# A change to a kernel

A Trainium2 kernel in raw Bass. Each change is traced through the code before it is run; then its result is given, and at the end why.

## The inputs

The reference program's inputs, by name, type and shape:

~~~text
x: float32 [32, 128, 128]
ctx_1024: float32 [32, 128, 128]
mask_BxS2_bf1: bool [32, 128]
g_xattn: float32 [2]
g_ffn: float32 [2]
L0_xattn_wq: float32 [128, 128]
L0_xattn_bq: float32 [128]
L0_xattn_wk: float32 [128, 128]
L0_xattn_bk: float32 [128]
L0_xattn_wv: float32 [128, 128]
L0_xattn_bv: float32 [128]
L0_xattn_wo: float32 [128, 128]
L0_xattn_bo: float32 [128]
L0_ffn_gate_w: float32 [128, 8]
L0_ffn_gate_b: float32 [8]
L0_ffn_w1: float32 [8, 128, 512]
L0_ffn_b1: float32 [8, 512]
L0_ffn_w2: float32 [8, 512, 128]
L0_ffn_b2: float32 [8, 128]
L1_xattn_Wq: float32 [128, 128]
L1_xattn_bq: float32 [128]
L1_xattn_Wk: float32 [128, 128]
L1_xattn_bk: float32 [128]
L1_xattn_Wv: float32 [128, 128]
L1_xattn_bv: float32 [128]
L1_xattn_Wo: float32 [128, 128]
L1_xattn_bo: float32 [128]
L1_ffn_W1: float32 [8, 128, 512]
L1_ffn_b1: float32 [8, 512]
L1_ffn_W2: float32 [8, 512, 128]
L1_ffn_b2: float32 [8, 128]
L1_ffn_Wr: float32 [128, 8]
L1_ffn_br: float32 [8]
~~~

## The kernel

This version passes the check below. Parts that the changes do not touch are left out, as marked.

~~~python
import numpy as np
from contextlib import ExitStack
import concourse.bass as bass
from concourse import mybir
from concourse.alu_op_type import AluOpType as ALU
class Group:
    def __init__(self, layer, turn, ring):
        self.layer, self.turn, self.ring = layer, turn, ring
    def at(self, k):
        r = self.ring + k
        return Group(self.layer, self.turn + r // 3, r % 3)
    @property
    def g(self):
        return self.turn * 3 + self.ring
    def count(self, n_groups):
        return self.turn * 3 + (self.ring + n_groups * self.layer)
    def laps(self, n_groups):
        return self.turn + self.layer * len(range(self.ring, n_groups, 3))
def wait(eng, sem, value):
    if isinstance(value, int) and value <= 0:
        return
    eng.wait_ge(sem, value)
def alone(eng, sem, value):
    wait(eng, sem, value)
    if not isinstance(value, int):
        eng.nop(nofuse=True)
def flamingo_kernel(nc, x, ctx_1024, mask_BxS2_bf1, g_xattn, g_ffn,
# ... lines 28 to 34 left out
    ACT = mybir.ActivationFunctionType
    AX = mybir.AxisListType.X
    NB, S, DM = x.shape
    H, DK = 16, 8
    GB = 2
    NG = NB // GB
    W = GB * S
    NP = H // 2
    PRODUCTS = [(0, 0), (0, 1), (0, 2), (1, 0), (1, 1), (2, 0)]
    NPR = len(PRODUCTS)
    RUNS = [(0, 3), (3, 2), (5, 1)]
    RP = 2 * NPR * DK
    RS = RP + 3
    RT = RS + 6
    E, F = L0_ffn_w1.shape[0], L0_ffn_w1.shape[2]
    FC = F // 128
    T = 128
    NT = NB * S // T + E - 1
    EPS = 1e-5
    SCALE = float(np.float32(1.0) / np.sqrt(np.float32(DK)))
    FILL = 1e8
# ... lines 56 to 59 left out
    with stack:
        def sb(name, shape, dt=f32):
            return stack.enter_context(nc.sbuf_tensor(name, shape, dt))
        def sem(name):
            return stack.enter_context(nc.semaphore(name))
        def row(ap):
            return ap.rearrange("(a n) -> a n", a=1)
# ... lines 67 to 79 left out
        ident = sb("ident", [128, 128])
# ... lines 81 to 85 left out
        mval = sb("mval", [NB, S])
        mparts = sb("mparts", [NB, 3, S], bf16)
        mres = sb("mres", [NB, S])
        EW = 2 * F + FC + DM
        ex = sb("ex", [128, E, EW])
        b1T = sb("b1T", [128, 2, E * FC])
        b1n = sb("b1n", [E * FC, 2, 128])
# ... lines 93 to 102 left out
        cnt_i = sb("cnt_i", [128, 2, E], i32)
        slot_f, slot = sb("slot_f", [128, NB]), sb("slot", [128, NB], u32)
        past, texp_f, texp = sb("past", [1, NT, E]), sb("texp_f", [1, NT]), sb("texp", [1, NT], i32)
        stg = [sb(f"stg{u}", [128, EW]) for u in range(2)]
        xs = [sb(f"xs{u}", [128, DM]) for u in range(2)]
        xsT = [sb(f"xsT{u}", [128, T]) for u in range(2)]
        hb = [sb(f"hb{u}", [128, FC, T]) for u in range(2)]
        hT = [sb(f"hT{u}", [128, FC, T]) for u in range(2)]
        ys = [sb(f"ys{u}", [128, DM]) for u in range(2)]
# ... lines 112 to 124 left out
        P = sb("P", [128, 2, 512])
# ... lines 126 to 129 left out
        R = sb("R", [128, GB, 128])
# ... lines 131 to 137 left out
        SB = [stack.enter_context(nc.psum_tensor(f"SB{i}", [128, 512], f32)) for i in range(2)]
        ST = [stack.enter_context(nc.psum_tensor(f"ST{i}", [128, 512], f32)) for i in range(2)]
        PV = [stack.enter_context(nc.psum_tensor(f"PV{i}", [128, 512], f32)) for i in range(2)]
        M = [stack.enter_context(nc.psum_tensor(f"M{i}", [128, 512], f32)) for i in range(2)]
        q_dram = nc.dram_tensor("q_parts", [3, 3, 2 * DK, NP * 2 * W], bf16, kind="Internal").ap()
        k_dram = nc.dram_tensor("k_parts", [3, 3, 2 * DK, NP * W], bf16, kind="Internal").ap()
        m_dram = nc.dram_tensor("mask_parts", [3, NB * S], bf16, kind="Internal").ap()
        xs_dram = nc.dram_tensor("tokens_by_expert", [NT * T, DM], f32, kind="Internal").ap()
        ys_dram = nc.dram_tensor("expert_outputs", [NT * T, DM], f32, kind="Internal").ap()
        s_ex, s_b1l, s_b1t, s_b1s, s_xz = (sem(n) for n in (
            "experts_loaded", "b1_loaded", "b1_transposed", "b1_stored", "tokens_zeroed"))
        s_ri, s_rt = sem("route_constants"), sem("route_steps")
        s_rx, s_rc, s_slot = sem("route_exp"), sem("route_counts"), sem("slots_ready")
        s_sc = sem("tokens_scattered")
        s_sg = [sem(f"stage_filled{u}") for u in range(2)]
        s_xl = [sem(f"tile_loaded{u}") for u in range(2)]
        s_ysw = [sem(f"tile_written{u}") for u in range(2)]
        s_ft, s_fte, s_f1, s_fb, s_fg, s_f2, s_fy = (sem(n) for n in (
            "tile_transposed", "tileT_stored", "hidden_done", "hidden_biased", "hidden_gelu", "expert_done", "expert_stored"))
# ... lines 157 to 186 left out
        NXZ = -(-NT * T // 1024)
        expert_ins = [(L0_ffn_w1, L0_ffn_b1, L0_ffn_w2, L0_ffn_b2), (L1_ffn_W1, L1_ffn_b1, L1_ffn_W2, L1_ffn_b2)]
        NXD = 8
        def span(gr_):
            return bass.ds(gr_.g * GB, GB) if not isinstance(gr_.g, int) else slice(gr_.g * GB, gr_.g * GB + GB)
        def one(index):
            return bass.ds(index, 1) if not isinstance(index, int) else slice(index, index + 1)
        def cols(gr_):
            return bass.ds(gr_.g * W, W) if not isinstance(gr_.g, int) else slice(gr_.g * W, gr_.g * W + W)
        def turns(layer, step):
            def parts(g):
                return {"A1": -3 <= g <= NG - 4, "A2": -2 <= g <= NG - 3, "B": -1 <= g <= NG - 2,
                        "C": 0 <= g <= NG - 1, "D": 1 <= g <= NG}
            first, rounds = 2, (NG - 5) // 3
            for g in range(-3, first):
                step(Group(layer, g // 3, g % 3), **parts(g))
            yield rounds, lambda i: [step(Group(layer, i + (first + u) // 3, (first + u) % 3), **parts(first))
                                     for u in range(3)]
            for g in range(first + 3 * rounds, NG + 1):
                step(Group(layer, g // 3, g % 3), **parts(g))
        def tile_rows(i):
            return slice(i * T, i * T + T) if isinstance(i, int) else bass.ds(i * T, T)
        def tile_laps(L, i, u):
            return L * len(range(u, NT, 2)) + (i // 2)
        def experts(eng, L, step):
            for i in range(-2, 2):
                step(L, i, i % 2, T2=True, F1=i >= -1, F2=i >= 0)
            full = (NT - 2) // 2 * 2
            with eng.Fori(1, full // 2) as h:
                for u in range(2):
                    step(L, h * 2 + u, u, T2=True, F1=True, F2=True)
            for i in range(full, NT):
                step(L, i, i % 2, T2=i + 2 < NT, F1=i + 1 < NT, F2=True)
        def attention(eng, layer, step):
            for n, body in turns(layer, step):
                with eng.Fori(0, n) as i:
                    body(i)
        block = stack.enter_context(nc.Block())
        @block.sync
        def _(sp):
# ... lines 227 to 229 left out
            for n in range(NXD):
                k = NB // NXD
                sp.dma_start(x_sb[:, n * k:(n + 1) * k, :], x[n * k:(n + 1) * k].rearrange("b s d -> s b d")).then_inc(s_x, 16)
            sp.dma_start(maskrep[:, :], mask_BxS2_bf1.rearrange("b s -> (b s)").partition_broadcast(128)).then_inc(s_mk, 16)
            sp.dma_start(mask8[:, :], mask_BxS2_bf1).then_inc(s_mk, 16)
            def expert_loads(L):
                w1, b1, w2, b2 = expert_ins[L]
                sp.dma_start(ex[:, :, 0:F], w1.rearrange("e p n -> p e n")).then_inc(s_ex, 16)
                for c in range(FC):
                    sp.dma_start(ex[:, :, F + c * DM:F + (c + 1) * DM],
                                 w2[:, c * 128:(c + 1) * 128, :].rearrange("e p n -> p e n")).then_inc(s_ex, 16)
                sp.dma_start(ex[:, :, 2 * F + FC:EW], b2.partition_broadcast(128)).then_inc(s_ex, 16)
            for L in range(2):
                sp.dma_start(b1n[:, L, :], expert_ins[L][1].rearrange("e (c p) -> (e c) p", p=128)).then_inc(s_b1l, 16)
            expert_loads(0)
# ... lines 245 to 256 left out
            def step(c, A1, A2, B, C, D):
                a, a1 = c.at(2), c.at(3)
                if A1:
                    alone(sp, s_cTp, a1.count(NG) - 2)
                    sp.dma_start(cg[a1.ring][:, :, :], ctx_1024[span(a1)].rearrange("b s d -> s b d")).then_inc(s_c[a1.ring], 16)
                if A2:
                    j, N = a.ring, a.count(NG)
                    alone(sp, s_st, (N - 3) * 8 + 8)
                    if isinstance(a.g, int) and a.g == 0:
                        sp.wait_ge(s_cst, 12)
                        sp.wait_ge(s_kz, 6)
                        sp.wait_ge(s_mpw, 16)
                        sp.wait_ge(s_dz, 48)
                        sp.wait_ge(s_xz, NXZ * 16)
                    alone(sp, s_qs, N + 1)
                    for s in range(2):
                        sp.dma_start(q_dram[j][:, s * DK:(s + 1) * DK, :].rearrange("t d (p s n) -> s (d p) t n", p=NP, s=2)[s],
                                     qp[64 * s:64 * s + 64, :, :]).then_inc(s_qw[j], 16)
                    alone(sp, s_ks, N + 1)
                    sp.dma_start(k_dram[j].rearrange("t r (p n) -> (r p) t n", p=NP), kp[:, :, :]).then_inc(s_kw[j], 16)
                    alone(sp, s_qw[j], (a.laps(NG) + 1) * 32)
                    for n, runs in RUNS:
                        t = PRODUCTS[n][0]
                        sp.dma_start(Qst[j][2 * DK * n:2 * DK * (n + runs)].rearrange("r p s b q -> r (p s b q)"),
                                     q_dram[j, t:t + 1].to_broadcast([runs, 2 * DK, NP * 2 * W])).then_inc(s_qr[j], 16)
                    alone(sp, s_kw[j], (a.laps(NG) + 1) * 16)
                    for n, runs in RUNS:
                        t = PRODUCTS[n][1]
                        sp.dma_start(Kst[j][2 * DK * n:2 * DK * (n + runs)].rearrange("r p b k -> r (p b k)"),
                                     k_dram[j, t:t + runs].rearrange("t r n -> (t r) n")).then_inc(s_kr[j], 16)
                    if a.layer == 1:
                        src = m_dram[:, cols(a)].rearrange("r (o n) -> r o n", o=1).to_broadcast([3, NP, W])
                        sp.dma_start(Kst[j][RP:RS].rearrange("r p b k -> r p (b k)"), src).then_inc(s_kr[j], 16)
            def tile_load(L, i, u):
                alone(sp, s_ft, L * NT + i - 1)
                sp.dma_start(xs[u][:, :], xs_dram[tile_rows(i), :]).then_inc(s_xl[u], 16)
            def tile_store(L, i, u):
                alone(sp, s_fy, L * NT + i + 1)
                sp.dma_start(ys_dram[tile_rows(i), :], ys[u][:, :]).then_inc(s_ysw[u], 16)
            def slot_step(L, i, u, T2, F1, F2):
                if T2:
                    tile_load(L, i + 2, u)
                if F2:
                    tile_store(L, i, u)
            for L in range(1 if stage == 0 else 2):
                attention(sp, L, step)
                if stage == 0:
                    break
                sp.wait_ge(s_sc, (L + 1) * NB * 16)
                experts(sp, L, slot_step)
                if L == 0:
                    for u in range(2):
                        sp.wait_ge(s_sg[u], len(range(u, NT, 2)))
                    expert_loads(1)
            if stage > 0:
                for g in range(NG):
# ... lines 313 to 321 left out
        def k_loads(gr_):
            plain, masked = len(RUNS) * 16, (len(RUNS) + 1) * 16
            if gr_.layer == 0:
                return (gr_.turn + 1) * plain
            return len(range(gr_.ring, NG, 3)) * plain + (gr_.turn + 1) * masked
        @block.gpsimd
        def _(pool):
# ... lines 329 to 342 left out
            def split(src, res, parts, steps, base, done):
                pool.tensor_copy(parts(0), src).then_inc(steps, 1)
                pool.wait_ge(steps, base + 1)
                pool.tensor_tensor(res, src, parts(0), ALU.subtract).then_inc(steps, 1)
                alone(pool, steps, base + 2)
                pool.tensor_copy(parts(1), res).then_inc(steps, 1)
                pool.wait_ge(steps, base + 3)
                pool.tensor_tensor(parts(2), res, parts(1), ALU.subtract).then_inc(done, 1)
            def rests(src, res, parts, rounded, rest, done, N):
                pool.wait_ge(rounded, 2 * N + 1)
                pool.tensor_tensor(res, src, parts[:, 0, :], ALU.subtract).then_inc(rest, 1)
                pool.wait_ge(rounded, 2 * N + 2)
                pool.tensor_tensor(parts[:, 2, :], res, parts[:, 1, :], ALU.subtract).then_inc(done, 1)
            def max_split(gr_, b):
                n = gr_.count(NG) * GB + b
                pool.wait_ge(s_max, gr_.count(NG) * 8 + 4 * b + 4)
                alone(pool, s_mTp, n - 1)
                split(negm[:, b, :, :], nres[:, b, :, :], lambda t: negp[:, b, :, t, :], s_ni, n * 3, s_ns)
            def rstd(stats, mv, ve, rs, s_stat, s_v, s_pw, N):
                alone(pool, s_stat, N + 1)
                pool.tensor_scalar_add(ve[:, :], mv[:, :, 1], EPS).then_inc(s_v, 1)
                pool.wait_ge(s_v, N + 1)
                pool.tensor_tensor(rs[:, :], ve[:, :], half[:, :], ALU.pow).then_inc(s_pw, 1)
            def gather(gr_, indices, N):
                j = gr_.ring
                pool.tensor_copy(ixg[j][:, :], indices).then_inc(s_ix, 1)
                alone(pool, s_ix, N + 1)
                for b in range(GB):
                    pool.indirect_dma_start(
                        out=yg[j][:, b, :], out_offset=None, in_=ys_dram[:, :],
                        in_offset=bass.IndirectOffsetOnAxis(ap=ixg[j][:, b:b + 1], axis=0)).then_inc(s_yg[j], 16)
            def step(c, A1, A2, B, C, D):
                s, a, d, a1 = c.at(1), c.at(2), c.at(-1), c.at(3)
                if A1 and a1.layer == 1:
                    gather(a1, slot[:, span(a1)], a1.g)
                if C:
                    max_split(c, 1)
                if A2:
                    N = a.count(NG)
                    rests(Qf[:, :], qres[:, :], qp, s_qi, s_qt, s_qs, N)
                    rests(Kf[:, :], kres[:, :], kp, s_ki, s_kt, s_ks, N)
                    pool.wait_ge(s_xn, N + 1)
                    pool.tensor_tensor(x_sb[:, span(a), :], x_sb[:, span(a), :],
                                       bor[:, a.layer:a.layer + 1, :].to_broadcast([128, GB, DM]), ALU.add).then_inc(s_xb, 1)
                if D:
                    rstd(st2, mv2, ve2, rs2, s_ag2, s_v2, s_pw2, d.count(NG))
                if B:
                    max_split(s, 0)
                if A1:
                    rstd(st1, mv1, ve1, rs1, s_ag1, s_v1, s_pw1, a1.count(NG))
                if D:
                    pool.wait_ge(s_xn2, d.count(NG) + 1)
                    pool.tensor_copy(xn2[:, span(d), :], xn2g[:, :, :]).then_inc(s_x2k, 1)
# ... lines 396 to 399 left out
            pool.affine_select(out=tri[:, :], in_=tri[:, :], compare_op=ALU.is_gt, fill=0.0, base=0,
                               pattern=[[1, 128]], channel_multiplier=-1).then_inc(s_ri, 1)
            pool.memset(ones[:, :], 1.0).then_inc(s_ri, 1)
            def slot_step(L, i, u, T2, F1, F2):
                if F1:
                    t = i + 1
                    e = pool.value_load(texp[0:1, one(t)], min_val=0, max_val=E - 1)
                    wait(pool, s_fy, L * NT + t - 1)
                    pool.tensor_copy(stg[1 - u][:, :], ex[:, bass.ds(e, 1), :].rearrange("p o n -> p (o n)")
                                     ).then_inc(s_sg[1 - u], 1)
            pool.wait_ge(s_wo_s, 5)
            for L in range(1 if stage == 0 else 2):
                if L == 1:
                    for u in range(2):
                        pool.wait_ge(s_ysw[u], len(range(u, NT, 2)) * 16)
                attention(pool, L, step)
                if stage == 0:
                    break
                pool.wait_ge(s_slot, L + 1)
                pool.wait_ge(s_ex, (L + 1) * 6 * 16)
                pool.wait_ge(s_b1s, L + 2)
                if L == 0:
                    pool.wait_ge(s_xz, NXZ * 16)
                else:
                    for u in range(2):
                        pool.wait_ge(s_xl[u], len(range(u, NT, 2)) * 16)
                for b in range(NB):
                    if b == 0:
                        pool.wait_ge(s_x2k, NG * (L + 1))
                    pool.indirect_dma_start(
                        out=xs_dram[:, :], out_offset=bass.IndirectOffsetOnAxis(ap=slot[:, b:b + 1], axis=0),
                        in_=xn2[:, b, :], in_offset=None).then_inc(s_sc, 16)
                experts(pool, L, slot_step)
            if stage > 0:
                for u in range(2):
                    pool.wait_ge(s_ysw[u], 2 * len(range(u, NT, 2)) * 16)
                for g in range(NG):
                    gr_ = Group(2, g // 3, g % 3)
# ... lines 438 to 441 left out
        def _(act):
            for L in range(2):
                for n in (0, 1):
                    act.dma_start(bnat[2 * L + n:2 * L + n + 1, :], row(bqkvo[L][n])).then_inc(s_bk, 16)
                act.dma_start(bvr[:, L, :], bqkvo[L][2].partition_broadcast(128)).then_inc(s_b, 16)
                act.dma_start(bor[:, L, :], bqkvo[L][3].partition_broadcast(128)).then_inc(s_b, 16)
                act.dma_start(gw[:, L, :], gates[L][0]).then_inc(s_b, 16)
                act.dma_start(gb[:, L, :], gates[L][1].partition_broadcast(128)).then_inc(s_b, 16)
# ... lines 450 to 453 left out
            def first_part(gr_, src, parts, ready, written, each, rounded):
                N = gr_.count(NG)
                act.wait_ge(ready, N + 1)
                if not (isinstance(N, int) and N == 0):
                    before = Group(0, (NG - 1) // 3, (NG - 1) % 3) if isinstance(gr_.g, int) and gr_.g == 0 else gr_.at(-1)
                    act.wait_ge(written[before.ring], (before.laps(NG) + 1) * each)
                act.activation(parts[:, 0, :], src[:, :], ACT.Copy).then_inc(rounded, 1)
            def second_part(gr_, res, parts, rest, rounded):
                act.wait_ge(rest, gr_.count(NG) + 1)
                act.activation(parts[:, 1, :], res[:, :], ACT.Copy).then_inc(rounded, 1)
            def keep_max(gr_, b):
                n = gr_.count(NG) * GB + b
                act.wait_ge(s_mTp, n + 1)
                wait(act, s_md[b], (gr_.count(NG)) * 32)
                act.activation(mT[:, b, :], M[b][0:48, 0:64].bitcast(bf16), ACT.Copy).then_inc(s_mTe, 1)
                act.wait_ge(s_mTe, n + 1)
                for s in range(2):
                    act.dma_start(Qst[gr_.ring][RS + 3 * s:RS + 3 * s + 3, :, s, b, :],
                                  mT[24 * s:24 * s + 24, b, :]).then_inc(s_md[b], 16)
            def step(c, A1, A2, B, C, D):
                s, a, d = c.at(1), c.at(2), c.at(-1)
                for n in range(8):
                    if C:
                        m = c.count(NG) * 8 + n
                        act.wait_ge(s_st, m + 1)
                        wait(act, s_pv, m - 1)
                        act.activation(P[:, n % 2, :], ST[n % 2][:, :], ACT.Exp).then_inc(s_exp, 1)
                    if n == 0 and A2:
                        act.wait_ge(s_xT, a.count(NG) + 1)
                        wait(act, s_q, a.count(NG))
                        act.activation(xT[:, :], M[0][:, 0:W], ACT.Copy).then_inc(s_xTe, 1)
                    if n == 1:
                        if C:
                            keep_max(c, 1)
                        if A2:
                            act.wait_ge(s_q, a.count(NG) + 1)
                            wait(act, s_qs, a.count(NG))
                            act.activation(Qf[:, :], M[0][:, 0:W], ACT.Identity, scale=SCALE,
                                           bias=bcol[:, 2 * a.layer:2 * a.layer + 1]).then_inc(s_qf, 1)
                            first_part(a, Qf, qp, s_qf, s_qw, 32, s_qi)
                    if n == 2 and A2:
                        act.wait_ge(s_cTp, a.count(NG) + 1)
                        wait(act, s_v, a.count(NG))
                        act.activation(cgT[:, :], M[1][:, 0:W], ACT.Copy).then_inc(s_cTe, 1)
                    if n == 2 and A2:
                        second_part(a, qres, qp, s_qt, s_qi)
                    if n == 3 and A2:
                        if a.layer == 0:
                            act.wait_ge(s_k, a.count(NG) + 1)
                            wait(act, s_ks, a.count(NG))
                            act.activation(Kf[:, :], M[0][:, 0:W], ACT.Identity, bias=bcol[:, 1:2]).then_inc(s_kf, 1)
                        first_part(a, Kf, kp, s_kf, s_kw, 16, s_ki)
                    if n == 4 and A2:
                        second_part(a, kres, kp, s_kt, s_ki)
                    if n == 5 and B:
                        keep_max(s, 0)
                    if n == 6 and D:
                        act.wait_ge(s_x2T, d.count(NG) + 1)
                        wait(act, s_lg, d.count(NG))
                        act.activation(x2T[:, :], M[1][:, 0:W], ACT.Copy).then_inc(s_x2Te, 1)
            def slot_step(L, i, u, T2, F1, F2):
                if T2:
                    n = L * NT + i + 2
                    act.wait_ge(s_ft, n + 1)
                    wait(act, s_f1, n - 1)
                    act.activation(xsT[u][:, :], M[u][:, 0:T], ACT.Copy).then_inc(s_fte, 1)
                if F1:
                    n = L * NT + i + 1
                    act.wait_ge(s_fb, n + 1)
                    wait(act, s_f2, n - 1)
                    act.activation(hT[1 - u][:, :, :], hb[1 - u][:, :, :], ACT.Gelu).then_inc(s_fg, 1)
            act.wait_ge(s_wo_s, 5)
            for L in range(1 if stage == 0 else 2):
                attention(act, L, step)
# ... lines 528 to 533 left out
        def _(dve):
# ... lines 535 to 581 left out
            def norm(gr_, b):
                n = gr_.count(NG) * GB + b
                dve.wait_ge(s_pv, gr_.count(NG) * 8 + 4 * b + 4)
                dve.reciprocal(R[:, b, :], PV[b][:, 128:256]).then_inc(s_rec, 1)
                dve.wait_ge(s_rec, n + 1)
                wait(dve, s_wo, n - 1)
                dve.tensor_tensor(cT[:, b, :], PV[b][:, 0:128], R[:, b, :], ALU.mult).then_inc(s_nrm, 1)
            def x_add(gr_, b):
                n = gr_.count(NG) * GB + b
                dve.wait_ge(s_wo, n + 1)
                dve.wait_ge(s_xb, gr_.count(NG) + 1)
                at = one(gr_.g * GB + b)
                dve.tensor_tensor(x_sb[:, at, :], x_sb[:, at, :],
                                  PV[b][:, 256:384].rearrange("p (o n) -> p o n", o=1), ALU.add).then_inc(s_xa, 1)
            def x_update(gr_, layer, N, j):
                dve.wait_ge(s_yg[j], (gr_.turn + 1 + (layer - 1) * len(range(j, NG, 3))) * GB * 16)
                for b in range(GB):
                    at = one(gr_.g * GB + b)
                    dve.scalar_tensor_tensor(x_sb[:, at, :], yg[j][:, b:b + 1, :], gate[:, at], x_sb[:, at, :],
                                             ALU.mult, ALU.add).then_inc(s_xu, 1)
            def stats(gr_, st, mv, s_stat, s_agg, s_used, N):
                alone(dve, s_used, N)
                for b in range(GB):
                    dve.bn_stats(st[:, b, :], x_sb[:, one(gr_.g * GB + b), :].rearrange("p o n -> p (o n)")).then_inc(s_stat, 1)
                for b in range(GB):
                    alone(dve, s_stat, N * GB + b + 1)
                    last = dve.bn_aggr(mv[:, b, :], st[:, b, :])
                last.then_inc(s_agg, 1)
            def normed(gr_, mv, rs, to, done):
                for b in range(GB):
                    last = dve.tensor_scalar(to(b), x_sb[:, one(gr_.g * GB + b), :], mv[:, b, 0:1], rs[:, b:b + 1],
                                             ALU.subtract, ALU.mult)
                last.then_inc(done, 1)
            def step(c, A1, A2, B, C, D):
                s, a, d, a1 = c.at(1), c.at(2), c.at(-1), c.at(3)
                for n in range(8):
# ... lines 618 to 668 left out
                    if n == 7:
                        if C:
                            x_add(c, 0)
                        if D:
                            dve.wait_ge(s_lg, d.count(NG) + 1)
                            dve.tensor_tensor(logits[:, span(d), :], M[0][:, 0:GB * E].rearrange("p (b e) -> p b e", e=E),
                                              gb[:, d.layer:d.layer + 1, :].to_broadcast([128, GB, E]), ALU.add).then_inc(s_lga, 1)
            def route(L):
                R0 = L * 16
                n = [R0]
                def then(ins):
                    n[0] += 1
                    ins.then_inc(s_rt, 1)
                    dve.wait_ge(s_rt, n[0])
                dve.wait_ge(s_b1s, L + 1)
                if L == 1:
                    for u in range(2):
                        dve.wait_ge(s_sg[u], len(range(u, NT, 2)))
                dve.tensor_copy(ex[:, :, 2 * F:2 * F + FC], b1T[:, L, :].rearrange("p (e c) -> p e c", c=FC)).then_inc(s_b1s, 1)
                dve.wait_ge(s_lga, NG * (L + 1))
                every = lambda a: a.rearrange("p (b o) -> p b o", o=1).to_broadcast([128, NB, E])
                by_e = lambda a: a.rearrange("p (e o) -> p e o", o=1).to_broadcast([128, E, NB])
# ... lines 691 to 700 left out
                then(dve.tensor_reduce(cnt[:, :], tot[:, :, :], AX, ALU.add))
                dve.tensor_scalar(cnt_i[:, 0, :], cnt[:, :], float(T - 1), None, ALU.add).then_inc(s_set, 1)
                dve.wait_ge(s_set, L * 5 + 1)
                dve.tensor_scalar(cnt_i[:, 1, :], cnt_i[:, 0, :], T.bit_length() - 1, None, ALU.arith_shift_right).then_inc(s_set, 1)
# ... lines 705 to 719 left out
                assert n[0] == R0 + 16
                dve.tensor_reduce(slot_f[:, :], pos[:, :, :].rearrange("p e b -> p b e"), AX, ALU.add).then_inc(s_sl, 1)
                dve.tensor_tensor(past[:, :, :], t_row[:, :, :],
                                  cumt[0:1, :].rearrange("p (o e) -> p o e", o=1).to_broadcast([1, NT, E]), ALU.is_ge).then_inc(s_sl, 1)
                dve.wait_ge(s_sl, L * 4 + 2)
                dve.tensor_copy(slot[:, :], slot_f[:, :]).then_inc(s_sl, 1)
                dve.tensor_reduce(texp_f[:, :], past[:, :, :], AX, ALU.add).then_inc(s_sl, 1)
                dve.wait_ge(s_sl, L * 4 + 4)
                if L == 1:
                    for u in range(2):
                        dve.wait_ge(s_sg[u], len(range(u, NT, 2)))
                dve.tensor_scalar(texp[:, :], texp_f[:, :], float(E - 1), None, ALU.min).then_inc(s_slot, 1)
                dve.wait_ge(s_rx, L + 1)
                dve.tensor_reduce(gsum[:, :], expd[:, :, :], AX, ALU.add).then_inc(s_gt, 1)
                dve.wait_ge(s_gt, L * 3 + 1)
                dve.reciprocal(gate[:, :], gsum[:, :]).then_inc(s_gt, 1)
                dve.wait_ge(s_gt, L * 3 + 2)
                dve.tensor_scalar(gate[:, :], gate[:, :], tg[:, 2 + L:3 + L], None, ALU.mult).then_inc(s_gt, 1)
                dve.wait_ge(s_gt, L * 3 + 3)
            def slot_step(L, i, u, T2, F1, F2):
                if F1:
                    n = L * NT + i + 1
                    dve.wait_ge(s_f1, n + 1)
                    wait(dve, s_fg, n - 1)
                    dve.tensor_tensor(hb[1 - u][:, :, :], SB[1 - u][:, :].rearrange("p (c t) -> p c t", c=FC),
                                      stg[1 - u][:, 2 * F:2 * F + FC].rearrange("p (c o) -> p c o", o=1).to_broadcast([128, FC, T]),
                                      ALU.add).then_inc(s_fb, 1)
                if F2:
                    n = L * NT + i
                    dve.wait_ge(s_f2, n + 1)
                    before = tile_laps(L, i, u)
                    wait(dve, s_ysw[u], before * 16)
                    dve.tensor_tensor(ys[u][:, :], ST[u][:, 0:DM], stg[u][:, 2 * F + FC:EW], ALU.add).then_inc(s_fy, 1)
            dve.wait_ge(s_ri, 2)
            dve.tensor_copy(e_row[:, :, :], e_int[:, :, :]).then_inc(s_rk, 1)
            dve.tensor_copy(t_row[:, :, :], t_int[:, :, :]).then_inc(s_rk, 1)
            dve.wait_ge(s_b1t, 1)
            dve.tensor_copy(b1T[:, :, :], M[1][:, 0:2 * E * FC].rearrange("p (l n) -> p l n", l=2)).then_inc(s_b1s, 1)
            dve.wait_ge(s_rk, 2)
            for L in range(1 if stage == 0 else 2):
                attention(dve, L, step)
                if stage == 0:
                    break
                route(L)
                experts(dve, L, slot_step)
            if stage > 0:
                for g in range(NG):
                    x_update(Group(2, g // 3, g % 3), 2, NG + g, g % 3)
        @block.tensor
        def _(pe):
            pe.wait_ge(s_id, 3)
            for m in range(8):
                if m == 0:
                    pe.wait_ge(s_w, 8 * 16)
                wait(pe, s_wte, m - 1)
                pe.transpose(M[m % 2][:, 0:128], wnat[:, m, :], ident[:, :]).then_inc(s_wtp, 1)
            pe.wait_ge(s_wte, 8)
            pe.wait_ge(s_bp, 1)
            pe.transpose(M[0][:, 0:4], bperm[:, :], ident[0:4, 0:4]).then_inc(s_bT, 1)
            pe.wait_ge(s_wo_s, 5)
            pe.wait_ge(s_cst, 12)
# ... lines 781 to 799 left out
            def shifted(gr_, n):
                m, b, k = gr_.count(NG) * 8 + n, n // 4, n % 4
                if k == 0:
                    pe.wait_ge(s_md[b], (gr_.count(NG) + 1) * 32)
                wait(pe, s_exp, m - 1)
                for e in range(2):
                    last = pe.matmul(ST[n % 2][:, 256 * e:256 * e + 256], Kst[gr_.ring][0:RT, 2 * k + e, b, :],
                                     Qst[gr_.ring][0:RT, 2 * k + e, :, b, :], start=True, stop=True)
                last.then_inc(s_st, 1)
# ... lines 809 to 822 left out
            def out_proj(gr_, b):
                pe.wait_ge(s_nrm, gr_.count(NG) * GB + b + 1)
                pe.matmul(PV[b][:, 256:384], cT[:, b, :], wT[:, 4 * gr_.layer + 3, :], start=True, stop=True).then_inc(s_wo, 1)
            def max_rows(gr_, b):
                alone(pe, s_ns, gr_.count(NG) * GB + b + 1)
                pe.transpose(M[b][0:48, 0:64].bitcast(bf16), negp[:, b, :, :, :].rearrange("q s t p -> q (s t p)"),
                             identb[:, :]).then_inc(s_mTp, 1)
            def step(c, A1, A2, B, C, D):
                s, a, d = c.at(1), c.at(2), c.at(-1)
                N = a.count(NG)
# ... lines 833 to 898 left out
                            last = pe.matmul(M[0][:, E * b:E * b + E], x2T[:, 128 * b:128 * b + 128], gw[:, d.layer, :],
                                             start=True, stop=True)
                        last.then_inc(s_lg, 1)
            def slot_step(L, i, u, T2, F1, F2):
                if T2:
                    n, t = L * NT + i + 2, i + 2
                    pe.wait_ge(s_xl[u], (tile_laps(L, t, u) + 1) * 16)
                    wait(pe, s_fte, n - 1)
                    pe.transpose(M[u][:, 0:T], xs[u][:, :], ident[:, :]).then_inc(s_ft, 1)
                if F1:
                    n, t = L * NT + i + 1, i + 1
                    pe.wait_ge(s_fte, n + 1)
                    pe.wait_ge(s_sg[1 - u], tile_laps(L, t, 1 - u) + 1)
                    wait(pe, s_fb, n - 1)
                    for c in range(FC):
                        last = pe.matmul(SB[1 - u][:, c * T:(c + 1) * T], stg[1 - u][:, c * 128:(c + 1) * 128], xsT[1 - u][:, :],
                                         start=True, stop=True)
                    last.then_inc(s_f1, 1)
                if F2:
                    n = L * NT + i
                    pe.wait_ge(s_fg, n + 1)
                    wait(pe, s_fy, n - 1)
                    for c in range(FC):
                        last = pe.matmul(ST[u][:, 0:DM], hT[u][:, c, :], stg[u][:, F + c * DM:F + (c + 1) * DM],
                                         start=(c == 0), stop=(c == FC - 1))
                    last.then_inc(s_f2, 1)
            for L in range(1 if stage == 0 else 2):
                attention(pe, L, step)
# ... lines 927 to 932 left out
                pe.matmul(PV[0][:, 256:512], ones[:, 0:128], chosen[:, :, :].rearrange("p b e -> p (b e)"),
                          start=True, stop=True).then_inc(s_rc, 1)
                pe.wait_ge(s_lga, NG * (L + 1))
                pe.wait_ge(s_x2Te, NG * (L + 1))
                experts(pe, L, slot_step)
                if L == 0:
                    pe.wait_ge(s_fy, NT)
                    pe.wait_ge(s_slot, 1)
_INS = ["x", "ctx_1024", "mask_BxS2_bf1", "g_xattn", "g_ffn",
        "L0_xattn_wq", "L0_xattn_bq", "L0_xattn_wk", "L0_xattn_bk", "L0_xattn_wv", "L0_xattn_bv", "L0_xattn_wo",
# ... lines 943 to 945 left out
def kernel(**inputs):
# ... lines 947 to 952 left out
    for name in _INS:
# ... lines 954 to 957 left out
        args.append(nc.dram_tensor(f"in_{name}_dram", a.shape, _mybir.dt.from_np(a.dtype), kind="ExternalInput").ap())
    out = nc.dram_tensor("out_0_dram", inputs["x"].shape, _mybir.dt.float32, kind="ExternalOutput").ap()
# ... lines 960 to 963 left out
~~~

## The check

Each version is built for the chip and then run in the instruction-level simulator with its race detector on. The run must end, and the outputs must be finite and agree with the reference within bounds. A version can fail by a data race, a semaphore race, a deadlock, NaN or inf, wrong values, a read of memory that it has not written, or a refusal by the build. The simulator fills memory that was never written with NaN and refuses most reads of bytes that still belong to an earlier tile. The race detector takes semaphore waits and drains, with what follows from them, as order. Queue order serves between TensorE's matmuls and transposes, except in the row-tile case below; on another engine it does not order a compute instruction's write after an earlier compute instruction's read, whatever the distance. It also counts as data races, when nothing orders them, two engines on one PSUM bank and 32-partition quadrant, reads included; two matmuls from different row tiles of one tiling mode into one bank and quadrant; and two Pool instructions in which different Q7 cores both read or both write the same 16 partitions, the cores being counted from each operand's start partition. A wait on an engine's compute instruction covers its earlier compute instructions. Most reads of SBUF or PSUM bytes last written under another tensor's name are refused, padding included.

## Change 1, to the kernel above

~~~diff
--- before.py
+++ after.py
@@ -3,6 +3,24 @@
 import concourse.bass as bass
 from concourse import mybir
 from concourse.alu_op_type import AluOpType as ALU
+class Tile:
+    def __init__(self, layer, lap, v):
+        self.layer, self.lap, self.v = layer, lap, v
+    def at(self, k):
+        v = self.v + k
+        return Tile(self.layer, self.lap + v // 4, v % 4)
+    @property
+    def i(self):
+        return self.lap * 4 + self.v
+    @property
+    def u(self):
+        return self.v % 2
+    def count(self, n_tiles):
+        return self.lap * 4 + (self.v + n_tiles * self.layer)
+    def laps2(self, n_tiles):
+        return self.lap * 2 + (self.v // 2 + self.layer * len(range(self.u, n_tiles, 2)))
+    def laps4(self, n_tiles):
+        return self.lap + self.layer * len(range(self.v, n_tiles, 4))
 class Group:
     def __init__(self, layer, turn, ring):
         self.layer, self.turn, self.ring = layer, turn, ring
@@ -86,7 +104,8 @@
         mval = sb("mval", [NB, S])
         mparts = sb("mparts", [NB, 3, S], bf16)
         mres = sb("mres", [NB, S])
-        EW = 2 * F + FC + DM
+        B1, B2, W2 = F, F + FC, F + FC + DM
+        EW = W2 + FC * DM
         ex = sb("ex", [128, E, EW])
         b1T = sb("b1T", [128, 2, E * FC])
         b1n = sb("b1n", [E * FC, 2, 128])
@@ -103,8 +122,9 @@
         cnt_i = sb("cnt_i", [128, 2, E], i32)
         slot_f, slot = sb("slot_f", [128, NB]), sb("slot", [128, NB], u32)
         past, texp_f, texp = sb("past", [1, NT, E]), sb("texp_f", [1, NT]), sb("texp", [1, NT], i32)
-        stg = [sb(f"stg{u}", [128, EW]) for u in range(2)]
-        xs = [sb(f"xs{u}", [128, DM]) for u in range(2)]
+        XR = 4
+        stg = [sb(f"stg{v}", [128, W2]) for v in range(XR)]
+        xs = [sb(f"xs{v}", [128, DM]) for v in range(XR)]
         xsT = [sb(f"xsT{u}", [128, T]) for u in range(2)]
         hb = [sb(f"hb{u}", [128, FC, T]) for u in range(2)]
         hT = [sb(f"hT{u}", [128, FC, T]) for u in range(2)]
@@ -149,8 +169,8 @@
         s_ri, s_rt = sem("route_constants"), sem("route_steps")
         s_rx, s_rc, s_slot = sem("route_exp"), sem("route_counts"), sem("slots_ready")
         s_sc = sem("tokens_scattered")
-        s_sg = [sem(f"stage_filled{u}") for u in range(2)]
-        s_xl = [sem(f"tile_loaded{u}") for u in range(2)]
+        s_sg = sem("stage_filled")
+        s_xl = [sem(f"tile_loaded{v}") for v in range(XR)]
         s_ysw = [sem(f"tile_written{u}") for u in range(2)]
         s_ft, s_fte, s_f1, s_fb, s_fg, s_f2, s_fy = (sem(n) for n in (
             "tile_transposed", "tileT_stored", "hidden_done", "hidden_biased", "hidden_gelu", "expert_done", "expert_stored"))
@@ -204,19 +224,17 @@
                                      for u in range(3)]
             for g in range(first + 3 * rounds, NG + 1):
                 step(Group(layer, g // 3, g % 3), **parts(g))
-        def tile_rows(i):
-            return slice(i * T, i * T + T) if isinstance(i, int) else bass.ds(i * T, T)
-        def tile_laps(L, i, u):
-            return L * len(range(u, NT, 2)) + (i // 2)
+        def rows(t):
+            return slice(t.i * T, t.i * T + T) if isinstance(t.i, int) else bass.ds(t.i * T, T)
         def experts(eng, L, step):
             for i in range(-2, 2):
-                step(L, i, i % 2, T2=True, F1=i >= -1, F2=i >= 0)
-            full = (NT - 2) // 2 * 2
-            with eng.Fori(1, full // 2) as h:
-                for u in range(2):
-                    step(L, h * 2 + u, u, T2=True, F1=True, F2=True)
-            for i in range(full, NT):
-                step(L, i, i % 2, T2=i + 2 < NT, F1=i + 1 < NT, F2=True)
+                step(Tile(L, i // 4, i % 4), T2=True, F1=i >= -1, F2=i >= 0)
+            rounds = (NT - 4) // 4
+            with eng.Fori(0, rounds) as h:
+                for u in range(2, 6):
+                    step(Tile(L, h + u // 4, u % 4), T2=True, F1=True, F2=True)
+            for i in range(2 + 4 * rounds, NT):
+                step(Tile(L, i // 4, i % 4), T2=i + 2 < NT, F1=i + 1 < NT, F2=True)
         def attention(eng, layer, step):
             for n, body in turns(layer, step):
                 with eng.Fori(0, n) as i:
@@ -236,9 +254,9 @@
                 w1, b1, w2, b2 = expert_ins[L]
                 sp.dma_start(ex[:, :, 0:F], w1.rearrange("e p n -> p e n")).then_inc(s_ex, 16)
                 for c in range(FC):
-                    sp.dma_start(ex[:, :, F + c * DM:F + (c + 1) * DM],
+                    sp.dma_start(ex[:, :, W2 + c * DM:W2 + (c + 1) * DM],
                                  w2[:, c * 128:(c + 1) * 128, :].rearrange("e p n -> p e n")).then_inc(s_ex, 16)
-                sp.dma_start(ex[:, :, 2 * F + FC:EW], b2.partition_broadcast(128)).then_inc(s_ex, 16)
+                sp.dma_start(ex[:, :, B2:W2], b2.partition_broadcast(128)).then_inc(s_ex, 16)
             for L in range(2):
                 sp.dma_start(b1n[:, L, :], expert_ins[L][1].rearrange("e (c p) -> (e c) p", p=128)).then_inc(s_b1l, 16)
             expert_loads(0)
@@ -287,17 +305,18 @@
                     if a.layer == 1:
                         src = m_dram[:, cols(a)].rearrange("r (o n) -> r o n", o=1).to_broadcast([3, NP, W])
                         sp.dma_start(Kst[j][RP:RS].rearrange("r p b k -> r p (b k)"), src).then_inc(s_kr[j], 16)
-            def tile_load(L, i, u):
-                alone(sp, s_ft, L * NT + i - 1)
-                sp.dma_start(xs[u][:, :], xs_dram[tile_rows(i), :]).then_inc(s_xl[u], 16)
-            def tile_store(L, i, u):
-                alone(sp, s_fy, L * NT + i + 1)
-                sp.dma_start(ys_dram[tile_rows(i), :], ys[u][:, :]).then_inc(s_ysw[u], 16)
-            def slot_step(L, i, u, T2, F1, F2):
-                if T2:
-                    tile_load(L, i + 2, u)
+            def tile_load(t):
+                alone(sp, s_ft, t.count(NT) - 3)
+                sp.dma_start(xs[t.v][:, :], xs_dram[rows(t), :]).then_inc(s_xl[t.v], 16)
+            def slot_step(t, T2, F1, F2):
+                if isinstance(t.i, int) and t.i == -2:
+                    for k in range(2, 4):
+                        tile_load(t.at(k))
+                if not isinstance(t.i, int) or t.i + 4 < NT:
+                    tile_load(t.at(4))
                 if F2:
-                    tile_store(L, i, u)
+                    alone(sp, s_fy, t.count(NT) + 1)
+                    sp.dma_start(ys_dram[rows(t), :], ys[t.u][:, :]).then_inc(s_ysw[t.u], 16)
             for L in range(1 if stage == 0 else 2):
                 attention(sp, L, step)
                 if stage == 0:
@@ -305,8 +324,8 @@
                 sp.wait_ge(s_sc, (L + 1) * NB * 16)
                 experts(sp, L, slot_step)
                 if L == 0:
-                    for u in range(2):
-                        sp.wait_ge(s_sg[u], len(range(u, NT, 2)))
+                    sp.wait_ge(s_sg, NT)
+                    sp.wait_ge(s_f2, NT)
                     expert_loads(1)
             if stage > 0:
                 for g in range(NG):
@@ -400,13 +419,6 @@
             pool.affine_select(out=tri[:, :], in_=tri[:, :], compare_op=ALU.is_gt, fill=0.0, base=0,
                                pattern=[[1, 128]], channel_multiplier=-1).then_inc(s_ri, 1)
             pool.memset(ones[:, :], 1.0).then_inc(s_ri, 1)
-            def slot_step(L, i, u, T2, F1, F2):
-                if F1:
-                    t = i + 1
-                    e = pool.value_load(texp[0:1, one(t)], min_val=0, max_val=E - 1)
-                    wait(pool, s_fy, L * NT + t - 1)
-                    pool.tensor_copy(stg[1 - u][:, :], ex[:, bass.ds(e, 1), :].rearrange("p o n -> p (o n)")
-                                     ).then_inc(s_sg[1 - u], 1)
             pool.wait_ge(s_wo_s, 5)
             for L in range(1 if stage == 0 else 2):
                 if L == 1:
@@ -416,20 +428,17 @@
                 if stage == 0:
                     break
                 pool.wait_ge(s_slot, L + 1)
-                pool.wait_ge(s_ex, (L + 1) * 6 * 16)
-                pool.wait_ge(s_b1s, L + 2)
                 if L == 0:
                     pool.wait_ge(s_xz, NXZ * 16)
                 else:
-                    for u in range(2):
-                        pool.wait_ge(s_xl[u], len(range(u, NT, 2)) * 16)
+                    for v in range(XR):
+                        pool.wait_ge(s_xl[v], len(range(v, NT, XR)) * 16)
                 for b in range(NB):
                     if b == 0:
                         pool.wait_ge(s_x2k, NG * (L + 1))
                     pool.indirect_dma_start(
                         out=xs_dram[:, :], out_offset=bass.IndirectOffsetOnAxis(ap=slot[:, b:b + 1], axis=0),
                         in_=xn2[:, b, :], in_offset=None).then_inc(s_sc, 16)
-                experts(pool, L, slot_step)
             if stage > 0:
                 for u in range(2):
                     pool.wait_ge(s_ysw[u], 2 * len(range(u, NT, 2)) * 16)
@@ -511,17 +520,19 @@
                         act.wait_ge(s_x2T, d.count(NG) + 1)
                         wait(act, s_lg, d.count(NG))
                         act.activation(x2T[:, :], M[1][:, 0:W], ACT.Copy).then_inc(s_x2Te, 1)
-            def slot_step(L, i, u, T2, F1, F2):
+            def slot_step(t, T2, F1, F2):
                 if T2:
-                    n = L * NT + i + 2
+                    t2 = t.at(2)
+                    n = t2.count(NT)
                     act.wait_ge(s_ft, n + 1)
                     wait(act, s_f1, n - 1)
-                    act.activation(xsT[u][:, :], M[u][:, 0:T], ACT.Copy).then_inc(s_fte, 1)
+                    act.activation(xsT[t2.u][:, :], M[t2.u][:, 0:T], ACT.Copy).then_inc(s_fte, 1)
                 if F1:
-                    n = L * NT + i + 1
+                    t1 = t.at(1)
+                    n = t1.count(NT)
                     act.wait_ge(s_fb, n + 1)
                     wait(act, s_f2, n - 1)
-                    act.activation(hT[1 - u][:, :, :], hb[1 - u][:, :, :], ACT.Gelu).then_inc(s_fg, 1)
+                    act.activation(hT[t1.u][:, :, :], hb[t1.u][:, :, :], ACT.Gelu).then_inc(s_fg, 1)
             act.wait_ge(s_wo_s, 5)
             for L in range(1 if stage == 0 else 2):
                 attention(act, L, step)
@@ -682,9 +693,8 @@
                     dve.wait_ge(s_rt, n[0])
                 dve.wait_ge(s_b1s, L + 1)
                 if L == 1:
-                    for u in range(2):
-                        dve.wait_ge(s_sg[u], len(range(u, NT, 2)))
-                dve.tensor_copy(ex[:, :, 2 * F:2 * F + FC], b1T[:, L, :].rearrange("p (e c) -> p e c", c=FC)).then_inc(s_b1s, 1)
+                    dve.wait_ge(s_sg, NT)
+                dve.tensor_copy(ex[:, :, B1:B2], b1T[:, L, :].rearrange("p (e c) -> p e c", c=FC)).then_inc(s_b1s, 1)
                 dve.wait_ge(s_lga, NG * (L + 1))
                 every = lambda a: a.rearrange("p (b o) -> p b o", o=1).to_broadcast([128, NB, E])
                 by_e = lambda a: a.rearrange("p (e o) -> p e o", o=1).to_broadcast([128, E, NB])
@@ -726,8 +736,8 @@
                 dve.tensor_reduce(texp_f[:, :], past[:, :, :], AX, ALU.add).then_inc(s_sl, 1)
                 dve.wait_ge(s_sl, L * 4 + 4)
                 if L == 1:
-                    for u in range(2):
-                        dve.wait_ge(s_sg[u], len(range(u, NT, 2)))
+                    dve.wait_ge(s_sg, NT)
+                    dve.wait_ge(s_f2, NT)
                 dve.tensor_scalar(texp[:, :], texp_f[:, :], float(E - 1), None, ALU.min).then_inc(s_slot, 1)
                 dve.wait_ge(s_rx, L + 1)
                 dve.tensor_reduce(gsum[:, :], expd[:, :, :], AX, ALU.add).then_inc(s_gt, 1)
@@ -736,20 +746,26 @@
                 dve.wait_ge(s_gt, L * 3 + 2)
                 dve.tensor_scalar(gate[:, :], gate[:, :], tg[:, 2 + L:3 + L], None, ALU.mult).then_inc(s_gt, 1)
                 dve.wait_ge(s_gt, L * 3 + 3)
-            def slot_step(L, i, u, T2, F1, F2):
+            def slot_step(t, T2, F1, F2):
+                if T2:
+                    t2 = t.at(2)
+                    e = dve.value_load(texp[0:1, one(t2.i)], min_val=0, max_val=E - 1)
+                    wait(dve, s_f1, t2.count(NT) - 3)
+                    wait(dve, s_fy, t2.count(NT) - 3)
+                    dve.tensor_copy(stg[t2.v][:, :], ex[:, bass.ds(e, 1), 0:W2].rearrange("p o n -> p (o n)")).then_inc(s_sg, 1)
                 if F1:
-                    n = L * NT + i + 1
+                    t1 = t.at(1)
+                    n = t1.count(NT)
                     dve.wait_ge(s_f1, n + 1)
                     wait(dve, s_fg, n - 1)
-                    dve.tensor_tensor(hb[1 - u][:, :, :], SB[1 - u][:, :].rearrange("p (c t) -> p c t", c=FC),
-                                      stg[1 - u][:, 2 * F:2 * F + FC].rearrange("p (c o) -> p c o", o=1).to_broadcast([128, FC, T]),
+                    dve.tensor_tensor(hb[t1.u][:, :, :], SB[t1.u][:, :].rearrange("p (c t) -> p c t", c=FC),
+                                      stg[t1.v][:, B1:B2].rearrange("p (c o) -> p c o", o=1).to_broadcast([128, FC, T]),
                                       ALU.add).then_inc(s_fb, 1)
                 if F2:
-                    n = L * NT + i
+                    n = t.count(NT)
                     dve.wait_ge(s_f2, n + 1)
-                    before = tile_laps(L, i, u)
-                    wait(dve, s_ysw[u], before * 16)
-                    dve.tensor_tensor(ys[u][:, :], ST[u][:, 0:DM], stg[u][:, 2 * F + FC:EW], ALU.add).then_inc(s_fy, 1)
+                    wait(dve, s_ysw[t.u], t.laps2(NT) * 16)
+                    dve.tensor_tensor(ys[t.u][:, :], ST[t.u][:, 0:DM], stg[t.v][:, B2:W2], ALU.add).then_inc(s_fy, 1)
             dve.wait_ge(s_ri, 2)
             dve.tensor_copy(e_row[:, :, :], e_int[:, :, :]).then_inc(s_rk, 1)
             dve.tensor_copy(t_row[:, :, :], t_int[:, :, :]).then_inc(s_rk, 1)
@@ -761,6 +777,8 @@
                 if stage == 0:
                     break
                 route(L)
+                dve.wait_ge(s_ex, (L + 1) * 6 * 16)
+                dve.wait_ge(s_b1s, L + 2)
                 experts(dve, L, slot_step)
             if stage > 0:
                 for g in range(NG):
@@ -899,27 +917,31 @@
                             last = pe.matmul(M[0][:, E * b:E * b + E], x2T[:, 128 * b:128 * b + 128], gw[:, d.layer, :],
                                              start=True, stop=True)
                         last.then_inc(s_lg, 1)
-            def slot_step(L, i, u, T2, F1, F2):
+            def slot_step(t, T2, F1, F2):
                 if T2:
-                    n, t = L * NT + i + 2, i + 2
-                    pe.wait_ge(s_xl[u], (tile_laps(L, t, u) + 1) * 16)
+                    t2 = t.at(2)
+                    n = t2.count(NT)
+                    pe.wait_ge(s_xl[t2.v], (t2.laps4(NT) + 1) * 16)
                     wait(pe, s_fte, n - 1)
-                    pe.transpose(M[u][:, 0:T], xs[u][:, :], ident[:, :]).then_inc(s_ft, 1)
+                    pe.transpose(M[t2.u][:, 0:T], xs[t2.v][:, :], ident[:, :]).then_inc(s_ft, 1)
                 if F1:
-                    n, t = L * NT + i + 1, i + 1
+                    t1 = t.at(1)
+                    n = t1.count(NT)
                     pe.wait_ge(s_fte, n + 1)
-                    pe.wait_ge(s_sg[1 - u], tile_laps(L, t, 1 - u) + 1)
+                    pe.wait_ge(s_sg, n + 1)
                     wait(pe, s_fb, n - 1)
                     for c in range(FC):
-                        last = pe.matmul(SB[1 - u][:, c * T:(c + 1) * T], stg[1 - u][:, c * 128:(c + 1) * 128], xsT[1 - u][:, :],
+                        last = pe.matmul(SB[t1.u][:, c * T:(c + 1) * T], stg[t1.v][:, c * 128:(c + 1) * 128], xsT[t1.u][:, :],
                                          start=True, stop=True)
                     last.then_inc(s_f1, 1)
                 if F2:
-                    n = L * NT + i
+                    n = t.count(NT)
+                    e = pe.value_load(texp[0:1, one(t.i)], min_val=0, max_val=E - 1)
                     pe.wait_ge(s_fg, n + 1)
                     wait(pe, s_fy, n - 1)
                     for c in range(FC):
-                        last = pe.matmul(ST[u][:, 0:DM], hT[u][:, c, :], stg[u][:, F + c * DM:F + (c + 1) * DM],
+                        last = pe.matmul(ST[t.u][:, 0:DM], hT[t.u][:, c, :],
+                                         ex[:, bass.ds(e, 1), W2 + c * DM:W2 + (c + 1) * DM].rearrange("p o n -> p (o n)"),
                                          start=(c == 0), stop=(c == FC - 1))
                     last.then_inc(s_f2, 1)
             for L in range(1 if stage == 0 else 2):
@@ -934,6 +956,8 @@
                           start=True, stop=True).then_inc(s_rc, 1)
                 pe.wait_ge(s_lga, NG * (L + 1))
                 pe.wait_ge(s_x2Te, NG * (L + 1))
+                pe.wait_ge(s_slot, L + 1)
+                pe.wait_ge(s_ex, (L + 1) * 6 * 16)
                 experts(pe, L, slot_step)
                 if L == 0:
                     pe.wait_ge(s_fy, NT)
~~~

### Trace

1. Hunks in diff order.
   - New class `Tile` (lap, v).
   - `ex` relaid as w1 | b1 | b2 | w2, with offsets `B1, B2, W2`.
   - `stg` becomes four buffers of `W2` columns; `xs` becomes four.
   - `s_sg` becomes one semaphore; `s_xl` becomes four.
   - `experts` loop is unrolled by four.
   - `expert_loads` uses the new offsets.
   - SP `tile_load` runs four tiles ahead; SP ends layer 0 with `s_sg` and `s_f2` waits.
   - Pool loses its expert loop and its `s_ex` and `s_b1s` waits; it waits on four `s_xl`.
   - ACT is only renamed.
   - DVE gets new route waits, stages tiles through `value_load`, and waits `s_ex`, `s_b1s` before `experts`.
   - PE reads `ex` directly for w2 through `value_load`, after new `s_slot` and `s_ex` waits.

2. Sizes. `SB` viewed as (c t) with T=128 gives FC=4, F=512. `PV[0][:, 256:512]` receives "p (b e)", so NB*E=256. S=128 from `W` used as 256 columns (`GB * S`), so NT=NB+E-1. Candidates are E=8, NB=32, NT=39; E=16, NT=31; E=4, NT=67. Each is 3 mod 4. NT=39 is used below.

3. Does the loop cover every tile once? The prefix runs i=-2..1. `rounds` = 35//4 = 8. h=0 gives i=2,3,4,5; h=4 gives 18..21; h=7 gives 30..33. The tail starts at 2+32=34 and runs to 38. In the loop T2 reaches tile 35. SP loads i+4 unconditionally there, at most 37, below 39. With NT at 0 or 1 mod 4 that load would overrun, but the widths in step 2 exclude those for the plausible E. In the tail, i=34 loads tile 38 and i=35 loads none. At i=-2, `Tile(L,-1,2)`: at(2)=tile 0, at(3)=tile 1, at(4)=lap 0, v 2=tile 2. Tiles 3, 4, 5 follow. Complete.

4. Is `xs[v]` free when loaded? `alone(sp, s_ft, t.count(NT) - 3)`: tile 4 waits 1, which is the transpose of tile 0; tile 20 waits 17. Layer 1, tile 0: count 39, wait 36, while `xs[0]` was last read by tile 36, whose transpose makes 37. By itself that is one short. SP passed `sp.wait_ge(s_f2, NT)` before, and the last expert matmul follows every transpose on PE, so the gap is covered.

5. `s_xl[v]`: PE waits `(t2.laps4(NT) + 1) * 16`. Tile 4 waits 32. Its load starts only after tile 0 is transposed, which itself waited 16, so one load per semaphore is in flight. Pool's layer 1 totals are 10, 10, 10, 9 loads, matching `len(range(v, NT, 4))`. All of layer 0's loads of `xs_dram` then precede the second scatter.

6. `stg[v]` overwrite. DVE for tile t2 waits `s_f1` and `s_fy` at count-3. Tile 4: both 1, so tile 0's w1 matmul, b1 add and b2 add are done. Layer 1 tile 0 waits 36 where tile 36 would need 37. The route's `dve.wait_ge(s_f2, NT)` covers PE reads, and the b2 add is an earlier DVE instruction that the route's later waits on `s_rt` and `s_gt` cover. Closed.

7. DVE now writes `stg` and later reads it itself; the Trainium skill's VectorE page says DRAIN does not make a same-engine read-after-write safe. Which wait stands between? The hb add waits `s_f1 >= n+1`, and PE's matmul for that tile waited `s_sg >= n+1`. Middle tile 20: `s_sg` 21, then `s_f1` 21, then the add. The b2 add sits behind `s_f2`, later still.

8. `texp`. It is written with `s_slot`, and afterwards DVE waits `s_gt` at L*3+3, a later DVE increment, before its `value_load`. PE waits `s_slot >= L+1`. The layer 1 overwrite waits `s_sg` 39 (the last DVE load precedes that copy) and `s_f2` 39 (the last PE load precedes that matmul). Both readers are covered.

9. `ex`. Ranges: w1 0:512, b1 512:516, b2 516:644, w2 644:1156 with DM=128. The DMAs and the DVE b1 write are disjoint. First read: DVE waits `s_ex` 96 and `s_b1s` 2; PE waits `s_ex` 96. Refill: SP waits `s_sg` 39 for DVE and `s_f2` 39 for PE. The layer 1 b1 write needs only DVE's staging reads ended, and `s_sg` 39 gives it; PE touches only columns from 644. Layer 1 waits are 192 and 3, exactly twelve DMAs and three increments.

10. Waits lost with the Pool block. Pool rewrites `xn2` in layer 1 while layer 0's scatters read it: Pool waits full `s_ysw`, thus `s_fy`, PE, `s_xl`, and SP's `s_sc >= NB*16`. `slot`, overwritten by DVE in layer 1, was read by the scatters: DVE's expert waits on `s_f2` lead through the same chain. Its readers in `gather` reach DVE through `s_yg`; part of that placement in the DVE `step` is left out, and it is unchanged.

11. Could the engines block one another? Step i: DVE stages i+2 needing `s_f1` and `s_fy` at i-1, both from earlier steps. PE F1 needs `s_sg` i+2, staged at step i-1. PE F2 needs gelu i, whose add is in DVE step i-1. SP load i+4 needs `s_ft` i+1, long issued. For i=38 only F2 remains. No cycle.

12. `ys`: `laps2` for tile 5 (lap 1, v 1) is 2, equal to 5//2. Layer 1 adds 20 or 19. The wait matches stores made. `M`, `SB`, `ST` keep their parity and guards.

13. Operands and space. The w2 operand is a fp32 moving operand in SBUF at a register offset with 128 columns, one bank out; `hT` and `ex` both start at partition 0. The DVE copy is SBUF to SBUF, 644 columns each side. Growth is 10304-9248+1024 = 2080 bytes; the total cannot be formed. `value_load` on DVE and PE makes more register values than Pool did; the printed code does not show an allocation limit. Hidden ACT, PE and `route` lines could hold an old name, which cannot be checked.

14. Weighing: no failure was found. The riskiest new access is PE's direct read of `ex` past `W2` against `expert_loads(1)`, closed by `sp.wait_ge(s_f2, NT)`; next is the shortened layer crossing of `stg[0]`, closed by the route's waits. The remaining doubt is a builder limit on registers or on PE dynamic operands. The forecast is a pass.

Verdict before the run: it passes the check (chance of passing: 83 in 100).

### Result

The version passed the check.

## Why change 1 passed

A near version deadlocked:

~~~text
DeadlockException: Deadlock detected!
simulate(): machine quiescent with 6 timeline(s) still parked — deadlock:
  Core 0: DVE waits for an instruction of its own.
  The program has branches, so an instruction said to be still to come may never run.
  Core 0: DVE is stuck at I-12519 (FusedRegOps, just before kernel.py:755): expert_stored (Sem124) is 0 and must be >= 1. DVE I-5344 (TensorTensor, kernel.py:768) would add 1, but comes 3 instructions after this wait, on the same engine; 21 more instructions would add to it.
[cut]
~~~

From that version to this one (the hunks that bear on the fault; 3 others are left out):

~~~diff
--- before.py
+++ after.py
@@ -124,5 +124,5 @@
         past, texp_f, texp = sb("past", [1, NT, E]), sb("texp_f", [1, NT]), sb("texp", [1, NT], i32)
         XR = 4
-        stg = [sb(f"stg{u}", [128, W2]) for u in range(2)]
+        stg = [sb(f"stg{v}", [128, W2]) for v in range(XR)]
         xs = [sb(f"xs{v}", [128, DM]) for v in range(XR)]
         xsT = [sb(f"xsT{u}", [128, T]) for u in range(2)]
@@ -751,7 +751,7 @@
                     t2 = t.at(2)
                     e = dve.value_load(texp[0:1, one(t2.i)], min_val=0, max_val=E - 1)
-                    wait(dve, s_f1, t2.count(NT) - 1)
-                    wait(dve, s_fy, t2.count(NT) - 1)
-                    dve.tensor_copy(stg[t2.u][:, :], ex[:, bass.ds(e, 1), 0:W2].rearrange("p o n -> p (o n)")).then_inc(s_sg, 1)
+                    wait(dve, s_f1, t2.count(NT) - 3)
+                    wait(dve, s_fy, t2.count(NT) - 3)
+                    dve.tensor_copy(stg[t2.v][:, :], ex[:, bass.ds(e, 1), 0:W2].rearrange("p o n -> p (o n)")).then_inc(s_sg, 1)
                 if F1:
                     t1 = t.at(1)
~~~

The riskiest place is DVE's staging in `slot_step`, because DVE both produces `s_fy` and waits on it. Step i stages tile i+2 before it runs F2 for tile i. With `wait(dve, s_fy, t2.count(NT) - 3)`, step i=0 asks for -1, which `wait` skips. The first real value is 1, for tile 4 at i=2, and F2 of tile 0 ran at i=0. In general the wait asks for i-1 stores, which DVE finished by step i-2.

The near version had two `stg` buffers, so tile 2 reused tile 0's and had to wait `count(NT) - 1`, which is 1 at i=0. The only increment that could supply it is F2 of tile 0, later in the same step. The message says so: "expert_stored (Sem124) is 0 and must be >= 1", and the TensorTensor that adds 1 "comes 3 instructions after this wait, on the same engine" (after the copy and the `hb` add).

Relaxing the wait is safe only because `stg[t2.v]` has four slots: tile 4 reuses tile 0's, whose readers are covered by `s_f1` and `s_fy` at 1. At the layer crossing the count is one short (36 against 37 for tile 36), and `dve.wait_ge(s_f2, NT)` covers the PE reads. The deciding rule, that a queue cannot pass its own unmet wait, comes from the message and the code.

On a chip. No chip run of this version is shown, and a pass in the simulator leaves that open.

The trace in hindsight. The forecast was right. Step 11 decided it, with "Step i: DVE stages i+2 needing `s_f1` and `s_fy` at i-1, both from earlier steps"; step 6 gave the matching reuse distance. Step 2 rested on a guess: it listed candidates for E and NT and worked with 39. The near message supports the residue: one adding instruction plus "21 more" makes 22, or 11 per layer, which is 2 in the prefix, 4 in the loop and 5 in the tail. A tail of 5 needs NT at 3 mod 4, so the unguarded load in step 3 stays inside. The pass settles the doubt in step 13 about builder limits and left-out names. Step 10 leaned partly on left-out DVE lines for `gather`.

To carry over. When buffer filling moves onto an engine that also raises the semaphore guarding reuse, check that the increment the wait needs lies earlier in that engine's own order, and that the buffer count matches the wait's distance, including where a layer's tile count is no multiple of the ring.
